# Latent attention with shared and routed mixture-of-experts feed-forward, four batches

A Trainium2 kernel in raw Bass, and a series of changes to it. Each change is traced through the code, then its result is given.

The kernel runs a software pipeline over steps `s`, one attention slot per step for 16 heads and 4 batches, while feed-forward tiles (16 shared, then 39 routed) run beside it. SP loads inputs, weights and sorted rows, TensorE multiplies and transposes into PSUM banks, ScalarE and VectorE split values into high and low parts and evacuate, and Pool does rotary work and the indirect DMAs. Routed rows are scattered into `xs_d` sorted by expert with their row number in column `D`; slots that hold no row stay zero. Each routed tile is loaded into a half of `xs`, `row_homes` copies its row numbers into `home`, and `result_home` scatters the result from a half of `ysb` to those rows of `ys_d`. Explicit semaphore counts order everything, with one `ld_xs` and one `st_y` semaphore per tile parity.

## The inputs

The reference program's inputs, by name, type and shape:

~~~text
L0_attn_x: float32 [4, 512, 256]
L0_attn_wq: float32 [256, 2048]
L0_attn_w_down: float32 [256, 128]
L0_attn_w_up: float32 [128, 4096]
L0_attn_wo: float32 [2048, 256]
L0_ffn_gate_w: float32 [8, 256]
L0_ffn_w1: float32 [8, 256, 176]
L0_ffn_w2: float32 [8, 176, 256]
L0_ffn_w3: float32 [8, 256, 176]
L0_ffn_sw1: float32 [256, 176]
L0_ffn_sw2: float32 [176, 256]
L0_ffn_sw3: float32 [256, 176]
~~~

## The kernel

This version passes the check below. Parts that the changes do not touch are left out, as marked.

~~~python
from contextlib import ExitStack
import concourse.bass as bass
import numpy as np
from concourse import mybir
B, T, D = 4, 512, 256
H, DH, DL = 16, 128, 128
E, HID, TOP_K = 8, 176, 2
ROUTED_SCALE = 2.5
ROPE_BASE = 10000.0
EPS = 1e-5
SCALE = DH ** -0.5
P = 128
KD = D // P
NT = T // P
TT = B * NT
PAIRS = H // 2
HIDDEN = (E + 1) * HID
HTILES = -(-HIDDEN // P)
FPAIRS = -(-HTILES // 2)
SLOTS = H * B
LEAD = 4
CPARTS = 3
BIG = 1e30
DX = D + 1
GROUPS = TT // 2
PER_GROUP = 2 * TOP_K
RTILES = (TOP_K * B * T + E * (P - 1)) // P
STILES = TT
FTILES = STILES + RTILES
F_AT = -3
GAPS = (STILES - 3, STILES - 2)
F_LAST = F_AT + FTILES - 1 + len(GAPS)
UP = 2 * HID
W13, W2C = KD * UP, 2 * D
FCOLS = W13 + W2C
PART = [slice(0, W13), slice(W13, FCOLS)]
# ... lines 37 to 39 left out
U32 = mybir.dt.uint32
I32 = mybir.dt.int32
ALU = mybir.AluOpType
ACT = mybir.ActivationFunctionType
AX = mybir.AxisListType
WQ, WK, WUV, WO = 0, 512, 768, 1024
ATTN_COLS = 1536
W1, W3, W2 = 0, 512, 1024
FFN_COLS = 1536
PT_AT = [0, 512, 896, 1152]
PR_AT = [0, 128, 384, 768]
PROBS = 1280
def cuts(start, count, every):
    edges = [start] + [n for n in range(start + 1, start + count) if n % every == 0] + [start + count]
    return list(zip(edges, edges[1:]))
def moe_attention_kernel(nc, x_d, attn_d, ffn_d, wdown_d, gate_d, cos_d, sin_d, mask_d, ident_d,
                         iota_d, sel_d, out_d):
    with ExitStack() as ctx:
        def sb(name, shape, dt=F32):
            return ctx.enter_context(nc.sbuf_tensor(name, shape, dt))
        def ps(name, shape):
            return ctx.enter_context(nc.psum_tensor(name, shape, F32))
        def sem(name):
            return ctx.enter_context(nc.semaphore(name))
        xs_d = nc.dram_tensor("xs_sorted", (RTILES * P, DX), F32).ap()
        ys_d = nc.dram_tensor("ys_tokens", (1 + TOP_K * TT * P, D), F32).ap()
        ws_d = nc.dram_tensor("expert_parts", (E, P, 2 * FCOLS), F32).ap()
# ... lines 67 to 72 left out
        c_lo = sb("c_lo", [P, TT, DL], F32R)
        xn = sb("xn", [P, TT, DX])
        cos_t = sb("cos_t", [P, T])
        sin_t = sb("sin_t", [P, T])
# ... lines 77 to 97 left out
        u_hi = sb("u_hi", [P, T], F32R)
        u_lo = sb("u_lo", [P, T], F32R)
        nbias = sb("nbias", [P, 2, NT])
        sums = sb("sums", [P, 4, NT])
        rsum = sb("rsum", [P, 4, NT])
        xs = sb("xs", [P, 2, DX])
        th = sb("th", [P, HID])
        gated = sb("gated", [P, HID])
        g = sb("g", [P, 2 * P])
        ysb = sb("ysb", [P, 2, D])
        bn = sb("bn", [P, NT, 6])
        mv = sb("mv", [P, TT, 2])
        std = sb("std", [P, TT])
        rstd = sb("rstd", [P, 3, TT])
        gate_r = sb("gate_r", [P, KD, E])
        gate = sb("gate", [P, KD, 2 * E], F32R)
        iota = sb("iota", [P, E])
        iota_e = sb("iota_e", [P, E])
        steps_r = sb("steps_r", [P, 2, E])
        steps_t = sb("steps_t", [P, 5, E])
        pick = sb("pick", [P, TOP_K, TT, E])
        best = sb("best", [P, TOP_K, TT])
        best_e = sb("best_e", [P, TT])
        topw = sb("topw", [P, TOP_K, TT])
        tsum = sb("tsum", [P, 2, TT])
        chosen = sb("chosen", [P, TT * E], BF16)
        before = sb("before", [P, P], BF16)
        ones = sb("ones", [P, P], BF16)
        tiles_of = sb("tiles_of", [P, 3, 2 * E])
        place = sb("place", [P, TOP_K, TT], I32)
        owner = sb("owner", [P, 40], I32)
        first_id = sb("first_id", [P, 1])
        home = sb("home", [P, 4], I32)
        s_bank = [ps(f"scores{i}", [P, T]) for i in range(2)]
        pt_bank = ps("probs_t", [P, T])
        u_bank = ps("u_acc", [P, T])
        qk_bank = ps("qk_proj", [P, T])
        f_bank = ps("ffn", [P, T])
        out_bank = [ps(f"out_acc{i}", [P, 2, D]) for i in range(2)]
        ld_x, ld_const = [sem(f"ld_x{b}") for b in range(B)], sem("ld_const")
        ld_table, ld_a = sem("ld_table"), sem("ld_a")
        ld_raw, st_part = sem("ld_raw"), [sem(f"st_part{n}") for n in range(3)]
        ld_xs, st_y = [sem(f"ld_xs{i}") for i in range(2)], [sem(f"st_y{i}") for i in range(2)]
        ld_w13, ld_w2 = sem("ld_w13"), sem("ld_w2")
        st_zero, st_rows, ld_rows = sem("st_zero"), sem("st_rows"), [sem(f"ld_rows{g}") for g in range(GROUPS)]
        st_out = sem("st_out")
        stats, var_ok, std_ok = sem("stats"), sem("var_ok"), sem("std_ok")
        inv_step = sem("inv_step")
        xn_ok, xt_ok, xhi_ok, xlo_ok = sem("xn_ok"), sem("xt_ok"), sem("xhi_ok"), sem("xlo_ok")
        wd_hi_ok, wd_lo_ok = sem("wd_hi_ok"), sem("wd_lo_ok")
        ct_ok, cthi_ok, ctlo_ok = sem("ct_ok"), sem("cthi_ok"), sem("ctlo_ok")
        c_ok, chi_ok, clo_ok = sem("c_ok"), sem("chi_ok"), sem("clo_ok")
        logit_ok, lcopy_ok, lsum_ok, tanh_ok = sem("logit_ok"), sem("lcopy_ok"), sem("lsum_ok"), sem("tanh_ok")
        route_step, chosen_ok, rank_ok, rcopy_ok, place_ok = (sem("route_step"), sem("chosen_ok"), sem("rank_ok"),
                                                              sem("rcopy_ok"), sem("place_ok"))
        const_ok, zero_ok = sem("const_ok"), sem("zero_ok")
        ids_ok, ids2_ok, home_ok = sem("ids_ok"), sem("ids2_ok"), sem("home_ok")
        wa_hi_ok, wa_lo_ok = sem("wa_hi_ok"), sem("wa_lo_ok")
        m_ok, m_hi_ok, m_lo_ok = sem("m_ok"), sem("m_hi_ok"), sem("m_lo_ok")
        part_hi_ok, part_lo_ok = sem("part_hi_ok"), sem("part_lo_ok")
        sh_hi_ok, sh_lo_ok = sem("sh_hi_ok"), sem("sh_lo_ok")
        proj_ok, swap_ok = sem("proj_ok"), sem("swap_ok")
        cosm_ok, sinm_ok, rot_ok, rhi_ok, rlo_ok = ([sem(f"{n}_{x}") for x in "qk"] for n in (
            "cosm_ok", "sinm_ok", "rot_ok", "rhi_ok", "rlo_ok"))
        score_ok, max_ok, exp_ok, rsum_ok = sem("score_ok"), sem("max_ok"), sem("exp_ok"), sem("rsum_ok")
# ... lines 163 to 169 left out
        N_CONST, N_TABLE = 4, 3
        wd_hi = m_hi[:, 1, 0:D].rearrange("p (k n) -> p k n", k=KD)
        wd_lo = m_lo[:, 1, 0:D].rearrange("p (k n) -> p k n", k=KD)
        wd_r = probs[:, 1, 0:D].rearrange("p (k n) -> p k n", k=KD)
        scan = xs[:, :, :].rearrange("p a d -> p (a d)")[:, 0:2 * 2 * TT * E].rearrange("p (a t e) -> p a t e", a=2, e=E)
        route_m = ysb[:, :, :].rearrange("p a d -> p (a d)")
        logit = route_m[:, 0:2 * TT * E].rearrange("p (t e) -> p t e", t=TT)
# ... lines 177 to 179 left out
        logit_bank = out_bank[1][:, :, :].rearrange("p n d -> p (n d)")
        zeros = u_lo[:, 0:DX].bitcast(F32)
        route_t = route_m[:, 0:40 * E].rearrange("p (t e) -> p t e", e=E)
        owner_f = route_m[:, 40 * E:40 * E + 40]
        back = [raw_f[:, n * D:n * D + D] for n in range(4)] + [raw_a[:, n * D:n * D + D] for n in range(6)] + [
            wt[:, n // 4, n % 4 * D:n % 4 * D + D].bitcast(F32) for n in range(6)]
        def f32(ap):
            return ap.bitcast(F32)
        def need(eng, semaphore, value):
            if value > 0:
                eng.wait_ge(semaphore, value)
        def flat(ap):
            return ap.rearrange("p t e -> p (t e)")
        def exists(m):
            return 0 <= m < SLOTS
        def where(m):
            return (m // 8) % 2, (m % 8) // 2, m % 2
        def prep(s):
            q, r = s // 8 + 1, s % 8
            return (q, r) if s >= 0 and q < PAIRS else (None, None)
        def ffn_tile(s):
            return s - F_AT - sum(g < s for g in GAPS) if F_AT <= s <= F_LAST and s not in GAPS else None
        def routed(f):
            return f - STILES if f is not None and f >= STILES else None
        def pro_batch(s):
            return s + LEAD + 1 if 0 <= s + LEAD + 1 < B else None
        LOGITS_AT, PICK_AT, PLACE_AT = -1, 0, 2
        RAW_DMAS = [0]
        for e in (E, *range(E)):
            RAW_DMAS.append(RAW_DMAS[-1] + 2 * len(cuts(e * HID, HID, 2 * P)))
            RAW_DMAS.append(RAW_DMAS[-1] + sum(len(cuts(e * HID + n, m, P)) for n, m in ((0, P), (P, HID - P))))
        RAW_DMAS = RAW_DMAS[2:]
        def part_steps(s):
            return (s + 3,) if 0 <= s + 3 < 2 * E else ()
        SCATTERS = {PLACE_AT + 1 + n: 3 + (n % 5 == 4) for n in range(10)}
        def scatter_steps(s):
            n = sum(m for at, m in SCATTERS.items() if at < s)
            return range(n, n + SCATTERS.get(s, 0))
        BACK = {F_LAST + 3: (0, 1), F_LAST + 4: (2, 3), F_LAST + 5: (4, 5), F_LAST + 6: (6, 7)}
        EARLY, MIDDLE, END = range(3)
        ADDS = {(58, EARLY): 0, (59, EARLY): 1, (60, EARLY): 2, (61, EARLY): 3, (61, MIDDLE): 4, (62, EARLY): 5,
                (62, MIDDLE): 6, (63, MIDDLE): 7}
        def late(m):
            return m > F_LAST + 1
        def turn_bank(m, j):
            return f_bank if late(m) and j % 2 else pt_bank
        def back_steps(s):
            return BACK.get(s, ())
        block = ctx.enter_context(nc.Block())
        @block.sync
        def _(sp):
            def expert_up(e):
                up = raw_f[:, 0:W13].rearrange("p (k w n) -> p k w n", k=KD, w=2)
                for a, z in cuts(e * HID, HID, 2 * P):
                    for w, base in enumerate((W1, W3)):
                        src = ffn_d[a // (2 * P)][:, base:base + 2 * D].rearrange("p (k n) -> p k n", k=KD)
                        at = a % (2 * P)
                        sp.dma_start(up[:, :, w, a - e * HID:z - e * HID],
                                     src[:, :, at:at + z - a]).then_inc(ld_raw, 16)
            def expert_down(e):
                for c in range(2):
                    first, rows = e * HID + c * P, min(P, HID - c * P)
                    for a, z in cuts(first, rows, P):
                        src = ffn_d[a // (2 * P)][a % P:a % P + z - a, W2 + a // P % 2 * D:W2 + a // P % 2 * D + D]
                        sp.dma_start(raw_f[a - first:z - first, W13 + c * D:W13 + c * D + D], src).then_inc(ld_raw, 16)
            for b in range(B):
                sp.dma_start(acc[:, NT * b:NT * b + NT, :],
                             x_d[b].rearrange("(i p) d -> p i d", p=P)).then_inc(ld_x[b], 16)
                if b == 0:
                    sp.dma_start(ident[:, :], ident_d).then_inc(ld_const, 16)
                    sp.dma_start(wd_r, wdown_d.rearrange("(k p) n -> p k n", p=P)).then_inc(ld_const, 16)
                    sp.dma_start(gate_r[:, :, :], gate_d.rearrange("(k p) n -> p k n", p=P)).then_inc(ld_const, 16)
                    sp.dma_start(iota[:, :], iota_d).then_inc(ld_const, 16)
                    sp.dma_start(raw_a[:, :], attn_d[0]).then_inc(ld_a, 16)
# ... lines 254 to 259 left out
            def zero_rows(n):
                third = RTILES // 3
                sp.dma_start(xs_d.rearrange("(t p) d -> p t d", p=P)[:, n * third:(n + 1) * third, :],
                             zeros.unsqueeze(1).to_broadcast([P, third, DX])).then_inc(st_zero, 16)
            def attn_weights(q):
                sp.wait_ge(wa_hi_ok, q)
                sp.wait_ge(wa_lo_ok, q)
                sp.wait_ge(m_ok, q)
                sp.dma_start(raw_a[:, :], attn_d[q]).then_inc(ld_a, 16)
# ... lines 269 to 283 left out
            def rows_in(t):
# ... lines 285 to 288 left out
                if t >= 2:
                    sp.wait_ge(fx_ok, t - 1)
                    sp.wait_ge(home_ok, t - 1)
                sp.dma_start(xs[:, t % 2, :], xs_d[t * P:(t + 1) * P, :]).then_inc(ld_xs[t % 2], 16)
            owner_reg = [None]
            def weights_in(t, part):
# ... lines 295 to 297 left out
                if part == 0:
                    if t == 0:
                        sp.wait_ge(place_ok, 2)
                        sp.wait_ge(st_part[0], 16 * 2 * E)
                        sp.wait_ge(st_part[1], 16 * E)
                        sp.wait_ge(st_part[2], 16 * E)
                    owner_reg[0] = sp.value_load(owner[0:1, t:t + 1], min_val=0, max_val=E - 1)
                    sp.wait_ge(hu_ok, f)
                else:
                    sp.wait_ge(y_ok, f)
                src = ws_d[bass.ds(owner_reg[0], 1)].rearrange("o p (a c) -> p (o a) c", a=2)
                c = slice(0, W13) if part == 0 else slice(W13, FCOLS)
                sp.dma_start(f32(wt[:, :, c]), src[:, :, c]).then_inc((ld_w13, ld_w2)[part], 16)
            def results_in(g):
                if g == 0:
                    for i in range(2):
                        sp.wait_ge(st_y[i], 16 * len(range(i, RTILES, 2)))
                    sp.wait_ge(m_ok, PAIRS)
                    sp.wait_ge(y_ok, FTILES)
# ... lines 317 to 321 left out
            for s in range(-LEAD, SLOTS):
# ... lines 323 to 333 left out
                for g in back_steps(s):
                    sp.wait_ge(ulo_ok, s)
                    results_in(g)
                f = ffn_tile(s)
                if f is None:
                    continue
# ... lines 340 to 355 left out
        def _(pe):
# ... lines 357 to 364 left out
            def value_output(bank):
                for hp in range(2):
                    last = pe.matmul(bank[:, hp * D:hp * D + D], raw_a[:, WUV + hp * DL:WUV + hp * DL + DL],
                                     raw_a[:, WO + hp * D:WO + hp * D + D], start=True, stop=True)
                last.then_inc(m_ok, 1)
            def x_rows(b, k, bank):
                for i in range(NT):
                    pe.wait_ge(xn_ok, NT * b + i + 1)
                    last = pe.transpose(bank[:, i * P:i * P + P], xn[:, NT * b + i, k * P:k * P + P], ident[:, :])
                last.then_inc(xt_ok, 1)
            def x_of(b):
                return [(xn_hi[:, k, b * T:b * T + T], xn_lo[:, k, b * T:b * T + T]) for k in range(KD)]
            def latent(b, bank):
                pe.wait_ge(xlo_ok, KD * (b + 1))
                product(bank, [((wd_hi[:, k, :], wd_lo[:, k, :]), x_of(b)[k]) for k in range(KD)],
                        True, True).then_inc(ct_ok, 1)
            def latent_rows(b, bank):
                for i in range(NT):
                    x = [(hi[:, i * P:i * P + P], lo[:, i * P:i * P + P]) for hi, lo in x_of(b)]
                    last = product(bank[:, i * P:i * P + P], [(x[k], (wd_hi[:, k, :], wd_lo[:, k, :])) for k in range(KD)],
                                   True, True)
                last.then_inc(c_ok, 1)
# ... lines 387 to 394 left out
            def ranks():
                pe.wait_ge(chosen_ok, 1)
                pe.wait_ge(add_ok, 2)
                pe.matmul(rank_bank[:, 0:TT * E], before[:, :], chosen[:, :], start=True, stop=True)
                pe.matmul(rank_bank[:, TT * E:2 * TT * E], ones[:, :], chosen[:, :], start=True,
                          stop=True).then_inc(rank_ok, 1)
# ... lines 401 to 495 left out
            def bank_free(f):
                if f <= STILES:
                    need(pe, ysh_ok, f)
                else:
                    pe.wait_ge(yev_ok, f - STILES)
            def sorted_rows(f):
# ... lines 502 to 506 left out
                for k in range(KD):
                    last = pe.transpose(f_bank[:, k * P:k * P + P], xs[:, t % 2, k * P:k * P + P], ident[:, :])
                last.then_inc(fx_ok, 1)
            def hidden(f):
# ... lines 511 to 560 left out
            for s in range(-LEAD, SLOTS):
                f = ffn_tile(s)
                q, r = prep(s)
                scores(s + 1, 0)
# ... lines 565 to 595 left out
        def _(ac):
            def m_parts(p_count, parity, bank):
                ac.wait_ge(m_ok, p_count)
                ac.activation(m_hi[:, parity, :], bank, ACT.Copy).then_inc(m_hi_ok, 1)
            def x_high(b, k, bank):
                ac.wait_ge(xt_ok, KD * b + k + 1)
                ac.activation(xn_hi[:, k, b * T:b * T + T], bank[:, :], ACT.Copy).then_inc(xhi_ok, 1)
            def latent(b, bank):
                ac.wait_ge(ct_ok, b + 1)
                ac.activation(ct_hi[:, b * T:b * T + T], bank, ACT.Copy).then_inc(cthi_ok, 1)
            def latent_rows(b, bank):
                ac.wait_ge(c_ok, b + 1)
                ac.activation(flat(c_hi[:, NT * b:NT * b + NT, :]), bank[:, :], ACT.Copy).then_inc(chi_ok, 1)
            def std_of(n, t):
                ac.wait_ge(var_ok, n + 1)
                ac.activation(std[:, t], rstd[:, 0, t], ACT.Sqrt).then_inc(std_ok, 1)
# ... lines 612 to 621 left out
            def batch_latents(b):
                if b is None:
                    return
                latent(b, latent_bank)
                latent_rows(b, u_bank)
            def copy_logits():
                ac.wait_ge(logit_ok, B)
                ac.activation(flat(logit), logit_bank[:, 0:TT * 2 * E], ACT.Copy).then_inc(lcopy_ok, 1)
            def gate_scores():
                ac.wait_ge(lsum_ok, 1)
                ac.activation(flat(score), flat(score), ACT.Tanh, scale=0.5).then_inc(tanh_ok, 1)
            def shared_parts():
                ac.wait_ge(ld_raw, 16 * RAW_DMAS[0])
                for c in PART:
                    last = ac.activation(wt[:, 0, c], raw_f[:, c], ACT.Copy)
                last.then_inc(sh_hi_ok, 1)
            def expert_parts(n):
                ac.wait_ge(ld_raw, 16 * RAW_DMAS[n + 1])
                need(ac, st_part[0], 16 * n)
                c = PART[n % 2]
                ac.activation(split[:, 0:c.stop - c.start], raw_f[:, c], ACT.Copy).then_inc(part_hi_ok, 1)
# ... lines 643 to 651 left out
            def rot_parts(m, which):
                if not exists(m):
                    return
                ac.wait_ge(rot_ok[which], m + 1)
                need(ac, score_ok, 4 * (m - 1))
                ac.activation(qk_hi[:, m % 2, which, :], rot[:, which, :], ACT.Copy).then_inc(rhi_ok[which], 1)
# ... lines 658 to 677 left out
            def u_parts(m):
                if not exists(m):
                    return
                need(ac, d_ok, 2 * m)
                ac.wait_ge(w_ok, 4 * (m + 1))
                ac.activation(u_hi[:, :], u_bank[:, :], ACT.Copy).then_inc(uhi_ok, 1)
# ... lines 684 to 702 left out
            def result(f):
                t = routed(f)
                if t is None:
                    return
                need(ac, st_y[t % 2], 16 * (t // 2))
                ac.wait_ge(y_ok, f + 1)
                ac.activation(ysb[:, t % 2, :], f_bank[:, 0:D], ACT.Copy).then_inc(yev_ok, 1)
# ... lines 710 to 718 left out
            for s in range(-LEAD, SLOTS):
                f, b, b1 = ffn_tile(s), pro_batch(s), pro_batch(s - 1)
                result(ffn_tile(s - 1))
                pt_parts(s, 2)
                exps(s + 1, 1)
# ... lines 724 to 753 left out
        def _(pool):
            pool.memset(raw_f[:, W13 + D:FCOLS], 0.0).then_inc(zero_ok, 1)
            pool.memset(g[:, :], 0.0).then_inc(zero_ok, 1)
            pool.memset(u_lo[:, 0:DX].bitcast(U32), 0).then_inc(zero_ok, 1)
            pool.memset(scan[:, :, 0:TT + 1, :], 0.0).then_inc(const_ok, 1)
            pool.memset(tiles_of[:, :, 0:E], 0.0).then_inc(const_ok, 1)
            pool.memset(ones[:, :], 1.0).then_inc(const_ok, 1)
            pool.wait_ge(ld_const, 16 * N_CONST)
            pool.tensor_scalar(iota_e[:, :], iota[:, :], 1.0, -float(E), ALU.mult, ALU.add).then_inc(const_ok, 1)
            for n in range(2):
                pool.tensor_scalar(steps_r[:, n, :], iota[:, :], float(P), float(n * E * P), ALU.mult,
                                   ALU.add).then_inc(const_ok, 1)
            for n in range(5):
                pool.tensor_scalar(steps_t[:, n, :], iota[:, :], 1.0, float(n * E), ALU.mult,
                                   ALU.add).then_inc(const_ok, 1)
            def weights_low(q):
                pool.wait_ge(wa_hi_ok, q + 1)
                pool.tensor_tensor(wa_lo[:, q % 2, :], raw_a[:, 0:WUV], f32(wa_hi[:, q % 2, :]),
                                   ALU.subtract).then_inc(wa_lo_ok, 1)
            weights_low(0)
            pool.wait_ge(ld_table, 16 * N_TABLE)
            def shared_parts():
                pool.wait_ge(sh_hi_ok, 1)
                for c in PART:
                    last = pool.tensor_tensor(wt[:, 1, c], raw_f[:, c], f32(wt[:, 0, c]), ALU.subtract)
                last.then_inc(sh_lo_ok, 1)
            def sin_product(m, which):
                if not exists(m):
                    return
                pool.wait_ge(swap_ok, 2 * m + which + 1)
                if which == 1:
                    pool.wait_ge(rot_ok[0], m + 1)
                pool.tensor_tensor(swapped[:, which, :], swapped[:, which, :], sin_t[:, :],
                                   ALU.mult).then_inc(sinm_ok[which], 1)
            def rotate(m, which):
                if not exists(m):
                    return
                pool.wait_ge(cosm_ok[which], m + 1)
                pool.wait_ge(sinm_ok[which], m + 1)
                pool.tensor_tensor(rot[:, which, :], rot[:, which, :], swapped[:, which, :],
                                   ALU.add).then_inc(rot_ok[which], 1)
            def rot_parts(m, which):
                if not exists(m):
                    return
                pool.wait_ge(rhi_ok[which], m + 1)
                pool.tensor_tensor(qk_lo[:, m % 2, which, :], rot[:, which, :], f32(qk_hi[:, m % 2, which, :]),
                                   ALU.subtract).then_inc(rlo_ok[which], 1)
            def scatter(n):
                k, t = divmod(n, TT)
                if n == 0:
                    pool.wait_ge(place_ok, 1)
                    pool.wait_ge(st_zero, 16 * 3)
                    pool.wait_ge(ids_ok, 1)
                if n == TT:
                    pool.wait_ge(st_rows, 16 * TT)
                    pool.tensor_scalar(xn[:, :, D:DX], xn[:, :, D:DX], 1.0, float(TT * P), ALU.mult,
                                       ALU.add).then_inc(ids2_ok, 1)
                    pool.wait_ge(ids2_ok, 1)
                pool.indirect_dma_start(out=xs_d, out_offset=bass.IndirectOffsetOnAxis(ap=place[:, k, t:t + 1], axis=0),
                                        in_=xn[:, t, :], in_offset=None).then_inc(st_rows, 16)
            def result_home(f):
                t = routed(f)
                if t is None:
                    return
                pool.wait_ge(home_ok, t + 1)
                pool.wait_ge(yev_ok, t + 1)
                need(pool, st_y[(t + 1) % 2], 16 * ((t + 1) // 2))
                pool.indirect_dma_start(out=ys_d,
                                        out_offset=bass.IndirectOffsetOnAxis(ap=home[:, t % 4:t % 4 + 1], axis=0),
                                        in_=ysb[:, t % 2, :], in_offset=None).then_inc(st_y[t % 2], 16)
            def row_homes(f):
                t = routed(f)
                if t is None:
                    return
                pool.wait_ge(ld_xs[t % 2], 16 * (t // 2 + 1))
                need(pool, st_y[t % 2], 16 * (t // 2 - 1))
                pool.tensor_copy(home[:, t % 4:t % 4 + 1], xs[:, t % 2, D:DX]).then_inc(home_ok, 1)
            for s in range(-LEAD, SLOTS):
                q, r = prep(s)
                sin_product(s + 3, 1)
                rotate(s + 3, 1)
                rot_parts(s + 3, 0)
                rot_parts(s + 3, 1)
                sin_product(s + 4, 0)
                if s == -LEAD:
                    shared_parts()
                if r == 2:
                    weights_low(q)
                for n in scatter_steps(s):
                    scatter(n)
                result_home(ffn_tile(s - 1))
                row_homes(ffn_tile(s + 1))
                if s == -LEAD + 1:
                    pool.tensor_scalar(before[:, :], mask[:, T - P:T], -1.0, None, ALU.is_lt).then_inc(const_ok, 1)
        @block.vector
        def _(ve):
            steps = {"route": 0, "inv": 0, "adds": 0, "shared": 0, "back": 0}
            def step(ins):
                steps["route"] += 1
                ins.then_inc(route_step, 1)
                ve.wait_ge(route_step, steps["route"])
            def variance(b):
                ve.wait_ge(ld_x[b], 16)
                need(ve, inv_step, b)
                for i in range(NT):
                    last = ve.bn_stats(bn[:, i, :], acc[:, NT * b + i, :])
                last.then_inc(stats, 1)
                ve.wait_ge(stats, b + 1)
                for i in range(NT):
                    last = ve.bn_aggr(mv[:, NT * b + i, :], bn[:, i, :])
                last.then_inc(inv_step, 1)
            def guarded(n, t, b):
                ve.wait_ge(inv_step, b)
                ve.tensor_scalar(rstd[:, 0, t], mv[:, t, 1], EPS, None, ALU.add).then_inc(var_ok, 1)
            def inverse_std(n, t):
                v, r, m = (rstd[:, k, t] for k in range(3))
                ve.wait_ge(std_ok, n + 1)
                step(ve.reciprocal(r, std[:, t]))
                step(ve.tensor_tensor(m, v, r, ALU.mult))
                step(ve.tensor_tensor(m, m, r, ALU.mult))
                step(ve.tensor_scalar(m, m, -0.5, 1.5, ALU.mult, ALU.add))
                step(ve.tensor_tensor(v, m, r, ALU.mult))
            def normalised(b):
                for t in range(NT * b, NT * b + NT):
                    ve.tensor_scalar(xn[:, t, 0:D], acc[:, t, :], mv[:, t, 0:1],
                                     rstd[:, 0, t:t + 1], ALU.subtract, ALU.mult).then_inc(xn_ok, 1)
            def x_low(b, k, bank):
                ve.wait_ge(xhi_ok, KD * b + k + 1)
                ve.tensor_tensor(xn_lo[:, k, b * T:b * T + T], bank[:, :],
                                 f32(xn_hi[:, k, b * T:b * T + T]), ALU.subtract).then_inc(xlo_ok, 1)
            def latent_low(b, bank):
                ve.wait_ge(cthi_ok, b + 1)
                ve.tensor_tensor(ct_lo[:, b * T:b * T + T], bank,
                                 f32(ct_hi[:, b * T:b * T + T]), ALU.subtract).then_inc(ctlo_ok, 1)
            def latent_rows(b, bank):
                ve.wait_ge(chi_ok, b + 1)
                ve.tensor_tensor(flat(c_lo[:, NT * b:NT * b + NT, :]), bank[:, :],
                                 f32(flat(c_hi[:, NT * b:NT * b + NT, :])), ALU.subtract).then_inc(clo_ok, 1)
            def m_parts(p_count, parity, bank):
                ve.wait_ge(m_hi_ok, p_count)
                ve.tensor_tensor(m_lo[:, parity, :], bank, f32(m_hi[:, parity, :]),
                                 ALU.subtract).then_inc(m_lo_ok, 1)
# ... lines 896 to 912 left out
            def batch_latents(b):
                if b is None:
                    return
                latent_low(b, latent_bank)
                latent_rows(b, u_bank)
            ve.wait_ge(ld_table, 16 * N_TABLE)
            def row_ids():
                below = route_m[:, 0:P]
                ve.wait_ge(const_ok, 3 + 1 + 2 + 5)
                step(ve.tensor_scalar(below, mask[:, T - P:T], -1.0, None, ALU.is_ge))
                step(ve.tensor_reduce(first_id[:, :], below, AX.X, ALU.add))
                ve.tensor_scalar(xn[:, :, D], steps_r[:, :, :].rearrange("p n e -> p (n e)"), first_id[:, 0:1],
                                 None, ALU.add).then_inc(ids_ok, 1)
            def route_sums():
                ve.wait_ge(lcopy_ok, 1)
                ve.tensor_tensor(score[:, :, :], logit[:, :, 0:E], logit[:, :, E:2 * E], ALU.add).then_inc(lsum_ok, 1)
            all_t = [P, TT, E]
            numbers = iota_e[:, :].unsqueeze(1).to_broadcast(all_t)
            def route_scores():
                ve.wait_ge(tanh_ok, 1)
                ve.wait_ge(const_ok, 3 + 1 + 2 + 5)
                step(ve.tensor_scalar(score[:, :, :], score[:, :, :], 0.5, 0.5, ALU.mult, ALU.add))
            def route_best(k):
                of = (score, work)[k]
                step(ve.tensor_reduce(best[:, k, :], of[:, :, :], AX.X, ALU.max))
                step(ve.tensor_tensor(pick[:, k, :, :], of[:, :, :],
                                      best[:, k, :].unsqueeze(2).to_broadcast(all_t), ALU.is_equal))
                step(ve.tensor_tensor(pick[:, k, :, :], pick[:, k, :, :], numbers, ALU.mult))
            def route_pick(k):
                step(ve.tensor_reduce(best_e[:, :], pick[:, k, :, :], AX.X, ALU.min))
                step(ve.tensor_tensor(pick[:, k, :, :], numbers, best_e[:, :].unsqueeze(2).to_broadcast(all_t),
                                      ALU.is_equal))
                if k == 0:
                    step(ve.scalar_tensor_tensor(out=work[:, :, :], in0=pick[:, 0, :, :], scalar=-4.0,
                                                 in1=score[:, :, :], op0=ALU.mult, op1=ALU.add))
                else:
                    ve.tensor_tensor(chosen[:, :].rearrange("p (t e) -> p t e", e=E), pick[:, 0, :, :],
                                     pick[:, 1, :, :], ALU.add).then_inc(chosen_ok, 1)
            def route_weights():
                step(ve.tensor_tensor(tsum[:, 0, :], best[:, 0, :], best[:, 1, :], ALU.add))
                step(ve.tensor_scalar(tsum[:, 0, :], tsum[:, 0, :], 1e-20, None, ALU.add))
                step(ve.reciprocal(tsum[:, 1, :], tsum[:, 0, :]))
                for k in range(TOP_K):
# ... lines 956 to 958 left out
            def copy_ranks():
                ve.wait_ge(rank_ok, 1)
                ve.tensor_copy(ranks_of, rank_bank[:, 0:2 * TT * E]).then_inc(rcopy_ok, 1)
# ... lines 962 to 964 left out
            def place_counts():
                ve.wait_ge(rcopy_ok, 1)
                step(ve.tensor_copy(scan[:, 0, TT + 1:2 * TT, :], count[:, 0:TT - 1, :]))
                for n, d in enumerate((1, 2, 4, 8)):
                    step(ve.tensor_tensor(scan[:, (n + 1) % 2, TT:2 * TT, :], scan[:, n % 2, TT:2 * TT, :],
                                          scan[:, n % 2, TT - d:2 * TT - d, :], ALU.add))
            def place_tiles():
                step(ve.tensor_tensor(best_e[:, 0:E], scan[:, 0, 2 * TT - 1, :], count[:, TT - 1, :], ALU.add))
                ve.tensor_tensor(score[:, :, :], scan[:, 0, TT:2 * TT, :], rank, ALU.add)
                step(ve.tensor_tensor(work[:, :, :], best_e[:, 0:E].unsqueeze(1).to_broadcast(all_t),
                                      flat(steps_r[:, :, :]).unsqueeze(2).to_broadcast(all_t), ALU.is_gt))
                step(ve.tensor_reduce(tiles_of[:, 0, E:2 * E], work[:, :, :].rearrange("p t e -> p e t"), AX.X, ALU.add))
            def place_starts():
                for to, of, d in ((1, 0, 1), (2, 1, 2), (1, 2, 4)):
                    step(ve.tensor_tensor(tiles_of[:, to, E:2 * E], tiles_of[:, of, E:2 * E],
                                          tiles_of[:, of, E - d:2 * E - d], ALU.add))
                step(ve.tensor_tensor(tiles_of[:, 2, E:2 * E], ends, tiles_of[:, 0, E:2 * E], ALU.subtract))
                step(ve.scalar_tensor_tensor(out=work[:, :, :],
                                             in0=tiles_of[:, 2, E:2 * E].unsqueeze(1).to_broadcast(all_t),
                                             scalar=float(P), in1=score[:, :, :], op0=ALU.mult, op1=ALU.add))
            def place_rows():
                for k in range(TOP_K):
                    last = ve.tensor_tensor(pick[:, k, :, :], pick[:, k, :, :], work[:, :, :], ALU.mult)
                step(last)
                for k in range(TOP_K):
                    last = ve.tensor_reduce(tsum[:, k, :], pick[:, k, :, :], AX.X, ALU.add)
                step(last)
                ve.tensor_copy(place[:, :, :], tsum[:, :, :]).then_inc(place_ok, 1)
            def place_owners():
                all_o = [P, 40, E]
                step(ve.tensor_tensor(route_t, flat(steps_t[:, :, :]).unsqueeze(2).to_broadcast(all_o),
                                      ends.unsqueeze(1).to_broadcast(all_o), ALU.is_ge))
                step(ve.tensor_reduce(owner_f, route_t, AX.X, ALU.add))
                ve.tensor_scalar(owner[:, :], owner_f, float(E - 1), None, ALU.min).then_inc(place_ok, 1)
            def cos_product(m, which):
                if not exists(m):
                    return
                ve.wait_ge(swap_ok, 2 * m + which + 1)
                need(ve, rlo_ok[which], m)
                ve.tensor_tensor(rot[:, which, :], qk_bank[:, :], cos_t[:, :], ALU.mult).then_inc(cosm_ok[which], 1)
            def rotate(m, which):
                if not exists(m):
                    return
                ve.wait_ge(cosm_ok[which], m + 1)
                ve.wait_ge(sinm_ok[which], m + 1)
                ve.tensor_tensor(rot[:, which, :], rot[:, which, :], swapped[:, which, :],
                                 ALU.add).then_inc(rot_ok[which], 1)
            def row_max(m, i):
                if not exists(m):
                    return
                ve.wait_ge(score_ok, 4 * m + NT - i)
                n = (i + 1) * P
                a = s_bank[i % 2][:, 0:n]
                ve.tensor_tensor_reduce(a, a, mask[:, T - n:T], -SCALE, 3e38, ALU.add, ALU.min,
                                        nbias[:, m % 2, i:i + 1]).then_inc(max_ok, 1)
            def invert_sums(m):
                if not exists(m):
                    return
                ve.wait_ge(exp_ok, 4 * m + NT)
                ve.reciprocal(rsum[:, m % 4, :], sums[:, m % 4, :]).then_inc(rsum_ok, 1)
            def pt_parts(m, j):
                if not exists(m):
                    return
                ve.wait_ge(pthi_ok, 4 * m + j + 1)
                n = T - j * P
                c = slice(PT_AT[j], PT_AT[j] + n)
# ... lines 1031 to 1038 left out
            def add_head(m, h):
# ... lines 1040 to 1047 left out
                for n in range(2):
                    i = 2 * h + n
                    a = acc[:, NT * b + i, :]
                    ve.scalar_tensor_tensor(out=a, in0=out_bank[h][:, n, :], scalar=rsum[:, m % 4, i:i + 1], in1=a,
                                            op0=ALU.mult, op1=ALU.add).then_inc(add_ok, 1)
                steps["adds"] += 2
            def expert_parts(n):
                ve.wait_ge(part_hi_ok, n + 1)
                c = PART[n % 2]
                ve.tensor_tensor(raw_f[:, c].bitcast(F32R), raw_f[:, c], f32(split[:, 0:c.stop - c.start]),
                                 ALU.subtract).then_inc(part_lo_ok, 1)
# ... lines 1059 to 1064 left out
            def gate_h(f):
# ... lines 1066 to 1069 left out
                ve.scalar_tensor_tensor(out=gated[:, :], in0=th[:, :], scalar=1.0, in1=f_bank[:, 0:HID],
                                        op0=ALU.add, op1=ALU.mult).then_inc(gated_ok, 1)
            def gate_up(f):
                if f is None:
# ... lines 1074 to 1077 left out
            def g_parts(f):
                if f is None:
                    return
                ve.wait_ge(ghi_ok, f + 1)
                ve.tensor_tensor(g_lo[:, :], f_bank[:, 0:2 * P], f32(g_hi[:, :]), ALU.subtract).then_inc(glo_ok, 1)
            def add_shared(f):
# ... lines 1084 to 1088 left out
                ve.scalar_tensor_tensor(out=a, in0=f_bank[:, 0:D], scalar=0.5, in1=a, op0=ALU.mult,
                                        op1=ALU.add).then_inc(ysh_ok, 1)
                steps["shared"] += 1
            def add_routed(g):
                ve.wait_ge(ld_rows[g], 16 * PER_GROUP)
                need(ve, add_ok, steps["adds"])
                for k in range(TOP_K):
                    for i in range(2):
# ... lines 1097 to 1100 left out
                        ve.scalar_tensor_tensor(out=acc[:, t, :], in0=of, scalar=topw[:, k, t:t + 1], in1=acc[:, t, :],
                                                op0=ALU.mult, op1=ALU.add).then_inc(yadd_ok, 1)
                steps["back"] += PER_GROUP
            def add_group(s, at):
                if (s, at) in ADDS:
                    add_routed(ADDS[s, at])
            for s in range(-LEAD, SLOTS + 1):
                f, b, b1 = ffn_tile(s), pro_batch(s), pro_batch(s - 1)
                q, r = prep(s)
                row_max(s + 1, 0)
                pt_parts(s, 2)
                add_shared(ffn_tile(s - 1))
                add_head(s - 1, 1)
                for n in part_steps(s - 1):
                    expert_parts(n)
                add_group(s, EARLY)
                sorted_parts(f)
                if s == PICK_AT:
# ... lines 1119 to 1121 left out
                if s == PICK_AT + 1:
                    route_best(1)
                    route_pick(1)
                if s == PLACE_AT:
                    place_counts()
                    place_tiles()
                if s == PLACE_AT + 1:
                    place_starts()
                    place_rows()
                if s == PLACE_AT + 2:
                    place_owners()
                    route_weights()
# ... lines 1134 to 1143 left out
                u_parts(s)
                add_group(s, MIDDLE)
                if r == 3:
                    m_parts(q + 1, q % 2, out_bank[0][:, :, :].rearrange("p n d -> p (n d)"))
# ... lines 1148 to 1161 left out
                if b is not None:
                    x_low(b, 0, u_bank)
                    x_low(b, 1, pt_bank)
                    if b + 1 < B:
                        normalised(b + 1)
                add_group(s, END)
def _pairs_of_heads(wq, w_up, wo):
    halves = np.concatenate([np.arange(0, DH, 2), np.arange(1, DH, 2)])
# ... lines 1170 to 1177 left out
def _pairs_of_hidden(w1, w3, w2, sw1, sw3, sw2):
# ... lines 1179 to 1181 left out
    for e in range(E + 1):
        at = slice(e * HID, (e + 1) * HID)
        up[0, :, at], up[1, :, at], down[at] = (w1[e], w3[e], w2[e]) if e < E else (sw1, sw3, sw2)
    blob = np.zeros((FPAIRS, P, FFN_COLS), w1.dtype)
    u = up.reshape(2, KD, P, FPAIRS, 2 * P).transpose(3, 2, 0, 1, 4)
# ... lines 1187 to 1189 left out
def _constants():
# ... lines 1191 to 1196 left out
    iota = np.tile(np.arange(E, dtype=np.float32), (P, 1))
    owner = np.arange(FPAIRS * 2 * P) // HID
    chosen = (owner[None, :] == np.arange(E + 1)[:, None])
    bf16_one = np.uint16(0x3F80)
    sel = np.where(np.tile(chosen, (CPARTS, 1)), bf16_one, np.uint16(0))
# ... lines 1202 to 1204 left out
def kernel(**inputs):
# ... lines 1206 to 1218 left out
    aps = {name: nc.dram_tensor(f"in_{name}", v.shape, mybir.dt.from_np(v.dtype), kind="ExternalInput").ap()
           for name, v in ins.items()}
    out = nc.dram_tensor("out", (B, T, D), F32, kind="ExternalOutput").ap()
# ... lines 1222 to 1226 left out
~~~

## The check

Each version is built for the chip and then run in the instruction-level simulator with its race detector on. The run must end, and the outputs must be finite and agree with the reference within bounds. A version can fail by a data race (a PSUM bank conflict among them), a semaphore race, a deadlock, NaN or inf, wrong values, a read of memory that it has not written, or a refusal by the build. The simulator fills memory that was never written with NaN and refuses most reads of bytes that still belong to an earlier tile.

## Change 1, to the kernel above

~~~diff
--- before.py
+++ after.py
@@ -127,7 +127,7 @@
         place = sb("place", [P, TOP_K, TT], I32)
         owner = sb("owner", [P, 40], I32)
         first_id = sb("first_id", [P, 1])
-        home = sb("home", [P, 4], I32)
+        home = sb("home", [P, 2], I32)
         s_bank = [ps(f"scores{i}", [P, T]) for i in range(2)]
         pt_bank = ps("probs_t", [P, T])
         u_bank = ps("u_acc", [P, T])
@@ -211,14 +211,14 @@
         RAW_DMAS = RAW_DMAS[2:]
         def part_steps(s):
             return (s + 3,) if 0 <= s + 3 < 2 * E else ()
-        SCATTERS = {PLACE_AT + 1 + n: 3 + (n % 5 == 4) for n in range(10)}
+        SCATTERS = {at: 3 for at in range(PLACE_AT + 1, PLACE_AT + 11)} | {PLACE_AT + 11: 2}
         def scatter_steps(s):
             n = sum(m for at, m in SCATTERS.items() if at < s)
             return range(n, n + SCATTERS.get(s, 0))
         BACK = {F_LAST + 3: (0, 1), F_LAST + 4: (2, 3), F_LAST + 5: (4, 5), F_LAST + 6: (6, 7)}
         EARLY, MIDDLE, END = range(3)
-        ADDS = {(58, EARLY): 0, (59, EARLY): 1, (60, EARLY): 2, (61, EARLY): 3, (61, MIDDLE): 4, (62, EARLY): 5,
-                (62, MIDDLE): 6, (63, MIDDLE): 7}
+        ADDS = {(61, EARLY): 0, (61, MIDDLE): 1, (61, END): 2, (62, EARLY): 3, (62, MIDDLE): 4, (62, END): 5,
+                (63, MIDDLE): 6, (63, END): 7}
         def late(m):
             return m > F_LAST + 1
         def turn_bank(m, j):
@@ -819,15 +819,15 @@
                 pool.wait_ge(yev_ok, t + 1)
                 need(pool, st_y[(t + 1) % 2], 16 * ((t + 1) // 2))
                 pool.indirect_dma_start(out=ys_d,
-                                        out_offset=bass.IndirectOffsetOnAxis(ap=home[:, t % 4:t % 4 + 1], axis=0),
+                                        out_offset=bass.IndirectOffsetOnAxis(ap=home[:, t % 2:t % 2 + 1], axis=0),
                                         in_=ysb[:, t % 2, :], in_offset=None).then_inc(st_y[t % 2], 16)
             def row_homes(f):
                 t = routed(f)
                 if t is None:
                     return
                 pool.wait_ge(ld_xs[t % 2], 16 * (t // 2 + 1))
-                need(pool, st_y[t % 2], 16 * (t // 2 - 1))
-                pool.tensor_copy(home[:, t % 4:t % 4 + 1], xs[:, t % 2, D:DX]).then_inc(home_ok, 1)
+                need(pool, st_y[t % 2], 16 * (t // 2))
+                pool.tensor_copy(home[:, t % 2:t % 2 + 1], xs[:, t % 2, D:DX]).then_inc(home_ok, 1)
             for s in range(-LEAD, SLOTS):
                 q, r = prep(s)
                 sin_product(s + 3, 1)
@@ -842,7 +842,7 @@
                 for n in scatter_steps(s):
                     scatter(n)
                 result_home(ffn_tile(s - 1))
-                row_homes(ffn_tile(s + 1))
+                row_homes(ffn_tile(s))
                 if s == -LEAD + 1:
                     pool.tensor_scalar(before[:, :], mask[:, T - P:T], -1.0, None, ALU.is_lt).then_inc(const_ok, 1)
         @block.vector
@@ -994,8 +994,8 @@
                 all_o = [P, 40, E]
                 step(ve.tensor_tensor(route_t, flat(steps_t[:, :, :]).unsqueeze(2).to_broadcast(all_o),
                                       ends.unsqueeze(1).to_broadcast(all_o), ALU.is_ge))
-                step(ve.tensor_reduce(owner_f, route_t, AX.X, ALU.add))
-                ve.tensor_scalar(owner[:, :], owner_f, float(E - 1), None, ALU.min).then_inc(place_ok, 1)
+                step(ve.tensor_reduce(owner_f[:, :], route_t, AX.X, ALU.add))
+                ve.tensor_scalar(owner[:, :], owner_f[:, :], float(E - 1), None, ALU.min).then_inc(place_ok, 1)
             def cos_product(m, which):
                 if not exists(m):
                     return
~~~

The change halves `home` to two columns, makes `row_homes` run one step later with a stricter `st_y` wait, respaces `SCATTERS` and `ADDS`, and writes `owner_f` as an explicit slice. Two things are to be checked: whether every `home` column stays unchanged until the `result_home` scatter reading it has ended, and whether the later `row_homes` still raises `home_ok` without a wait cycle through `rows_in`.

`row_homes` for routed tile t writes column `t % 2`, and the scatter of t reads it after `home_ok` t + 1. The column's next writer is tile t + 2, which waits for `st_y[t % 2]` at 16 * (t // 2 + 1). Scatters of that parity up to t number t // 2 + 1, and scatter t + 2 needs `home_ok` t + 3, raised by that same writer. The count is therefore reached only when scatter t has ended.

At step t + 15 Pool issues `result_home` for t - 1, then `row_homes` for t. The latter waits for scatter t - 2, issued a step earlier, and for `rows_in(t)`, which needs `home_ok` t - 1, raised by `row_homes` for t - 2. Scatter t - 1 needs `yev_ok` t, and `result` for t - 1 waits for scatter t - 3. None of these needs `row_homes` for t, so no circle forms.

`SCATTERS` still sums to 10 * 3 + 2 = 32 and ends at step 13, before routed tile 0 at step 15. `ADDS` names each group once, in order, after the last `BACK` step, 59. `back` has 16 slots, two for each of the eight groups, and the groups still go in order. `owner_f[:, :]` is the same view.

Verdict: it passes the check.

Result: the version passed the check.

## Change 2, to the kernel above

~~~diff
--- before.py
+++ after.py
@@ -819,7 +819,7 @@
                 pool.wait_ge(yev_ok, t + 1)
                 need(pool, st_y[(t + 1) % 2], 16 * ((t + 1) // 2))
                 pool.indirect_dma_start(out=ys_d,
-                                        out_offset=bass.IndirectOffsetOnAxis(ap=home[:, t % 4:t % 4 + 1], axis=0),
+                                        out_offset=bass.IndirectOffsetOnAxis(ap=home[:, t % 2:t % 2 + 1], axis=0),
                                         in_=ysb[:, t % 2, :], in_offset=None).then_inc(st_y[t % 2], 16)
             def row_homes(f):
                 t = routed(f)
~~~

The change makes the scatter in `result_home` take its row offsets from column `t % 2` of `home`, while `row_homes` and the buffer's four columns stay as they were. Two things are to be checked: whether the column read for each routed tile is the one `row_homes` wrote for that tile, and whether no `row_homes` write reaches that column while the scatter may still read it.

At step s Pool issues `result_home` for routed tile s - 16 and then `row_homes` for tile s - 14. `row_homes` puts tile 2's row numbers in column 2 % 4 = 2. The scatter of tile 2 now reads column 2 % 2 = 0, which tile 0 filled. That scatter goes to tile 0's rows, a wrong value, but values are compared only once the run has ended.

The next writer of column 0 is tile 4. At step 18 Pool issues the scatter of tile 2, whose end takes `st_y[0]` from 16 to 32, and straight after it `row_homes` for tile 4. That one waits for `st_y[0]` at 16 * (4 // 2 - 1) = 16, a count that scatter 0 reached alone. Its wait on `ld_xs[0]` concerns the load of `xs`.

The wait was sized for a column whose last reader is tile t - 4, but the last reader of columns 0 and 1 is now tile t - 2. The `tensor_copy` into column 0 may therefore run while the indirect DMA of tile 2 still takes its offsets from it: a data race on `home`.

Verdict: it fails with a data race.

Result: the version failed with a data race.

~~~text
RaceCondition: Single-core race (core 0)
WRITE(home) without proper synchronization with prior op READ(home) that updates st_y0 to 32, but this WRITE only waited on st_y0 >= 16.
Prior Instruction I-11514 :  PL DMACopy out=[dt.float32@ys_tokens_set:[[256, 4097], [1, 256]]] in=[dt.float32@ysb_set:[[512, 128], [1, 256]], dt.int32@home_set:[[4, 128], [1, 1]], R[Pool_last_index_11512]] queue=qPoolDynamic mode=Copy oob_is_err=True cce_op=AluOpType.bypass single_packet=False ant_dge_precooked=False  update:S[st_y0]+=16
Current Instruction I-11517 :  PL TensorCopy wait:S[st_y0]>=16 out=[dt.int32@home_set:[[4, 128], [1, 1]]] in=[dt.float32@xs_set+256:[[514, 128], [1, 1]]]  update:S[home_ok]++1
~~~

## Change 3, on top of change 1

This one passes the check and is taken as given; later changes start from it.

~~~diff
--- before.py
+++ after.py
@@ -994,8 +994,8 @@
                 all_o = [P, 40, E]
                 step(ve.tensor_tensor(route_t, flat(steps_t[:, :, :]).unsqueeze(2).to_broadcast(all_o),
                                       ends.unsqueeze(1).to_broadcast(all_o), ALU.is_ge))
-                step(ve.tensor_reduce(owner_f[:, :], route_t, AX.X, ALU.add))
-                ve.tensor_scalar(owner[:, :], owner_f[:, :], float(E - 1), None, ALU.min).then_inc(place_ok, 1)
+                step(ve.tensor_reduce(owner_f, route_t, AX.X, ALU.add))
+                ve.tensor_scalar(owner[:, :], owner_f, float(E - 1), None, ALU.min).then_inc(place_ok, 1)
             def cos_product(m, which):
                 if not exists(m):
                     return
~~~

## Change 4, on top of change 3

~~~diff
--- before.py
+++ after.py
@@ -217,8 +217,8 @@
             return range(n, n + SCATTERS.get(s, 0))
         BACK = {F_LAST + 3: (0, 1), F_LAST + 4: (2, 3), F_LAST + 5: (4, 5), F_LAST + 6: (6, 7)}
         EARLY, MIDDLE, END = range(3)
-        ADDS = {(61, EARLY): 0, (61, MIDDLE): 1, (61, END): 2, (62, EARLY): 3, (62, MIDDLE): 4, (62, END): 5,
-                (63, MIDDLE): 6, (63, END): 7}
+        ADDS = {(58, EARLY): 0, (59, EARLY): 1, (60, EARLY): 2, (61, EARLY): 3, (61, MIDDLE): 4, (62, EARLY): 5,
+                (62, MIDDLE): 6, (63, MIDDLE): 7}
         def late(m):
             return m > F_LAST + 1
         def turn_bank(m, j):
~~~

The change puts the eight `add_routed` groups back at the earlier schedule, from step 58 to step 63, leaving `BACK` alone. Two things are to be checked: whether each group's `ld_rows` wait can be met by a `results_in` whose own waits need nothing VectorE issues later, and whether every `acc` update by `add_routed` stays ordered with the `add_head` updates around it.

`BACK` loads groups 0 and 1 at step 56, 2 and 3 at 57, 4 and 5 at 58, 6 and 7 at 59. SP first waits for `ulo_ok` at s, which covers slots up to s - 1, so work of step s - 1 or earlier. Group 0 also waits for all scatters, `m_ok` at 8 and `y_ok` at 55; the last routed tile runs at step 53, its scatter is issued at step 54, and `prep` ends at step 55. VectorE first asks for group 0 at step 58. `back` has 16 slots, two for each of the eight groups, so no group takes a slot of another. The lines that fill a slot are left out, but `ADDS` and `BACK` are now those of the printed kernel, which passes.

For `acc`, `add_routed` waits for `add_ok` at `steps["adds"]`, which counts every `add_head` update built before it. At step 58 `add_head(s - 1, 1)` for slot 57 stands before `add_group(s, EARLY)`, so it is counted. In the other direction `steps["back"]` rises by 4 at the call itself, so counts built on it follow the moved calls. Groups still go 0 to 7, 32 updates in all.

Verdict: it passes the check.

Result: the version passed the check.
